# A change to a kernel

A Trainium2 kernel in Tile for eight cores. Each change is traced through the code before it is run; then its result is given, and at the end why.

## The reference

~~~python
import numpy as np
import jax
import jax.numpy as jnp
def _softmax(x, axis=-1):
    return jax.nn.softmax(x, axis=axis)
def _gelu(x):
    return jax.nn.gelu(x, approximate=True)
def _silu(x):
    return jax.nn.silu(x)
def _sigmoid(x):
    return jax.nn.sigmoid(x)
def _layernorm(x, axis=-1, eps=1e-05):
    m = jnp.mean(x, axis=axis, keepdims=True)
    v = jnp.var(x, axis=axis, keepdims=True)
    return (x - m) / jnp.sqrt(v + eps)
def _scatter_add(tgt, idx, src, axis=0):
    return tgt.at[idx].add(src)
def _segment_sum(src, seg, n):
    return jax.ops.segment_sum(src, seg, n)
kernel_name = 'mk_seq_postln_d1_jaxref_r8_d7400a'
def setup_float32(seed: int=0):
    np.random.seed(seed)
    _w = jnp.asarray
    def _L0_attn_setup():
        import jax, jax.numpy as jnp
        import numpy as np
        B, N, D, H = (8, 128, 128, 16)
        HD = D // H
        SCALE = HD ** (-0.5)
        key = jax.random.key(0)
        k1, k2, k3, k4, k5 = jax.random.split(key, 5)
        return {'x': jax.random.normal(k1, (B, N, D), dtype=jnp.float32), 'qkv_w': jax.random.normal(k2, (3 * D, D), dtype=jnp.float32) * 0.02, 'qkv_b': jax.random.normal(k3, (3 * D,), dtype=jnp.float32) * 0.02, 'fc_w': jax.random.normal(k4, (D, D), dtype=jnp.float32) * 0.02, 'fc_b': jax.random.normal(k5, (D,), dtype=jnp.float32) * 0.02}
    _L0_attn_in = _L0_attn_setup()
    def _L0_ffn_setup():
        import jax, jax.numpy as jnp
        import numpy as np
        D_IN, D_HID = (128, 512)
        def _ternary(key, shape):
            return jax.random.randint(key, shape, -1, 2).astype(jnp.float32)
        def _tlin(x, w, s):
            return jnp.einsum('bsi,oi->bso', x, w) * s
        key = jax.random.key(0)
        ks = jax.random.split(key, 12)
        inv = lambda fan: 1.0 / np.sqrt(fan).astype(np.float32)
        return {'x': jax.random.normal(ks[0], (4, 256, D_IN), dtype=jnp.float32), 'w1_w': _ternary(ks[1], (D_HID, D_IN)), 'w1_s': jax.random.uniform(ks[2], (D_HID,), dtype=jnp.float32) * inv(D_IN), 'w2_w': _ternary(ks[3], (D_HID, D_IN)), 'w2_s': jax.random.uniform(ks[4], (D_HID,), dtype=jnp.float32) * inv(D_IN), 'h1_w': _ternary(ks[5], (D_HID, D_HID)), 'h1_s': jax.random.uniform(ks[6], (D_HID,), dtype=jnp.float32) * inv(D_HID), 'h2_w': _ternary(ks[7], (D_HID, D_HID)), 'h2_s': jax.random.uniform(ks[8], (D_HID,), dtype=jnp.float32) * inv(D_HID), 'w3_w': _ternary(ks[9], (D_IN, D_HID)), 'w3_s': jax.random.uniform(ks[10], (D_IN,), dtype=jnp.float32) * inv(D_HID)}
    _L0_ffn_in = _L0_ffn_setup()
    _d = {'L0_attn_x': _L0_attn_in['x'], 'L0_attn_qkv_w': _L0_attn_in['qkv_w'], 'L0_attn_qkv_b': _L0_attn_in['qkv_b'], 'L0_attn_fc_w': _L0_attn_in['fc_w'], 'L0_attn_fc_b': _L0_attn_in['fc_b'], 'L0_ffn_w1_w': _L0_ffn_in['w1_w'], 'L0_ffn_w1_s': _L0_ffn_in['w1_s'], 'L0_ffn_w2_w': _L0_ffn_in['w2_w'], 'L0_ffn_w2_s': _L0_ffn_in['w2_s'], 'L0_ffn_h1_w': _L0_ffn_in['h1_w'], 'L0_ffn_h1_s': _L0_ffn_in['h1_s'], 'L0_ffn_h2_w': _L0_ffn_in['h2_w'], 'L0_ffn_h2_s': _L0_ffn_in['h2_s'], 'L0_ffn_w3_w': _L0_ffn_in['w3_w'], 'L0_ffn_w3_s': _L0_ffn_in['w3_s']}
    _x0 = _d['L0_attn_x']
    _d['L0_attn_x'] = jax.random.normal(jax.random.fold_in(jax.random.key(0), 1), (4, 512, 128), dtype=_x0.dtype)
    del _x0
    return _d
def reference_float32(L0_attn_x, L0_attn_qkv_w, L0_attn_qkv_b, L0_attn_fc_w, L0_attn_fc_b, L0_ffn_w1_w, L0_ffn_w1_s, L0_ffn_w2_w, L0_ffn_w2_s, L0_ffn_h1_w, L0_ffn_h1_s, L0_ffn_h2_w, L0_ffn_h2_s, L0_ffn_w3_w, L0_ffn_w3_s):
    def _L0_attn_ref(x, qkv_w, qkv_b, fc_w, fc_b):
        import jax, jax.numpy as jnp
        import numpy as np
        B, N, D, H = (8, 128, 128, 16)
        HD = D // H
        SCALE = HD ** (-0.5)
        b, n, d = x.shape
        qkv = (jnp.einsum('bnd,ed->bne', x, qkv_w) + qkv_b).reshape(b, n, H, 3 * HD)
        q, k, v = jnp.split(qkv, 3, axis=-1)
        q = q.transpose(0, 2, 1, 3)
        k = k.transpose(0, 2, 1, 3)
        v = v.transpose(0, 2, 1, 3)
        attn = jax.nn.softmax(jnp.einsum('bhqd,bhkd->bhqk', q, k) * SCALE, axis=-1)
        out = jnp.einsum('bhqk,bhkd->bhqd', attn, v)
        out = out.transpose(0, 2, 1, 3).reshape(b, n, d)
        return jnp.einsum('bnd,ed->bne', out, fc_w) + fc_b + x
    def _L0_ffn_ref(x, w1_w, w1_s, w2_w, w2_s, h1_w, h1_s, h2_w, h2_s, w3_w, w3_s):
        import jax, jax.numpy as jnp
        import numpy as np
        D_IN, D_HID = (128, 512)
        def _ternary(key, shape):
            return jax.random.randint(key, shape, -1, 2).astype(jnp.float32)
        def _tlin(x, w, s):
            return jnp.einsum('bsi,oi->bso', x, w) * s
        h = jax.nn.silu(_tlin(x, w1_w, w1_s)) * _tlin(x, w2_w, w2_s)
        h = jax.nn.gelu(_tlin(h, h1_w, h1_s), approximate=False)
        h = jax.nn.gelu(_tlin(h, h2_w, h2_s), approximate=False)
        return _tlin(h, w3_w, w3_s)
    x = L0_attn_x
    x = _layernorm(x + _L0_attn_ref(x, L0_attn_qkv_w, L0_attn_qkv_b, L0_attn_fc_w, L0_attn_fc_b), axis=-1)
    x = _layernorm(x + _L0_ffn_ref(x, L0_ffn_w1_w, L0_ffn_w1_s, L0_ffn_w2_w, L0_ffn_w2_s, L0_ffn_h1_w, L0_ffn_h1_s, L0_ffn_h2_w, L0_ffn_h2_s, L0_ffn_w3_w, L0_ffn_w3_s), axis=-1)
    return x
_drawn_inputs = setup_float32
def setup_float32(seed=0):
    import zlib
    import numpy as np
    out = dict(_drawn_inputs(seed))
    spreads = {}
    factors = {'L0_attn_qkv_w': 8.0,
     'L0_attn_qkv_b': 8.0,
     'L0_attn_fc_w': 8.0,
     'L0_attn_fc_b': 5.495,
     'L0_ffn_w1_w': 8.0,
     'L0_ffn_w1_s': 8.0,
     'L0_ffn_w2_w': 8.0,
     'L0_ffn_w2_s': 8.0,
     'L0_ffn_h1_w': 8.0,
     'L0_ffn_h1_s': 8.0,
     'L0_ffn_h2_w': 8.0,
     'L0_ffn_h2_s': 8.0,
     'L0_ffn_w3_w': 8.0,
     'L0_ffn_w3_s': 8.0}
    for name, (base, spread) in spreads.items():
        noise = np.random.default_rng([zlib.crc32(name.encode()), seed]).standard_normal(out[name].shape)
        drawn = base * np.exp(spread * noise) if base else spread * noise
        out[name] = jnp.asarray(drawn.astype(out[name].dtype))
    for name, factor in factors.items():
        out[name] = (out[name] * factor).astype(out[name].dtype)
    return out
def setup_inputs():
    return {k: jnp.asarray(v).astype(jnp.bfloat16) for k, v in setup_float32(0).items()}
def reference(**inputs):
    out = reference_float32(**{k: v.astype(jnp.float32) for k, v in inputs.items()})
    return jax.tree.map(lambda v: v.astype(jnp.bfloat16), out)
~~~

## The kernel

This version passes the check below.

~~~python
import contextlib
import math
import concourse.bass as bass
import concourse.tile as tile
from concourse import mybir
from concourse.libnrt import ArmIdentity
from concourse.kernels.custom_comms.operand import get_peer_info
AF = mybir.ActivationFunctionType
OP = mybir.AluOpType
AX = mybir.AxisListType
ENG = mybir.EngineType
F32 = mybir.dt.float32
BF = mybir.dt.bfloat16
SCALE = 8 ** -0.5
EPS = 1e-5
SHIFT = 70.0 / SCALE
ARMS = 128
GROW = 1.0234375
L_MIN = 1e-34
def input_shard_spec():
    batch = ("core_a", "core_b")
    spec = {"L0_attn_x": (batch, None, None)}
    for n in ("w1", "w2"):
        spec[f"L0_ffn_{n}_w"] = (batch, None)
        spec[f"L0_ffn_{n}_s"] = (batch,)
    for n in ("h1", "h2"):
        spec[f"L0_ffn_{n}_w"] = (batch, "hbm")
        spec[f"L0_ffn_{n}_s"] = (batch,)
    return spec
def _rank_addr(arm, r):
    want = arm.logical - arm.logical % 8 + r
    for k in range(ARMS):
        a = ArmIdentity(k, n=ARMS)
        if a.logical == want and a.pa.rid == arm.pa.rid:
            return a.pa
    raise ValueError(want)
def kernel(tc, ins, outs):
    nc = tc.nc
    out = outs[0]
    with tc.sbuf_pool(name="cst", bufs=1) as cst, tc.sbuf_pool(name="wrk", bufs=2) as wrk, \
            tc.sbuf_pool(name="pp", bufs=1) as pp, \
            tc.psum_pool(name="ps", bufs=2) as ps:
        order = {ENG.PE, ENG.Activation, ENG.DVE, ENG.Pool, ENG.SP}
        k = _Kernel(tc, nc, ins, cst, wrk, ps, pp)
        with contextlib.ExitStack() as spool:
            k.pss = spool.enter_context(tc.psum_pool(name="pss", bufs=2))
            with tc.manual_schedule(engines=order):
                k.start()
                k.front()
            with tc.manual_schedule(engines={ENG.Activation}):
                k.attend()
                spool.close()
                k.clear()
                with tc.collective(replica_groups=[list(range(8))], shared_outs=[k.every[:]], sems=1) as cc, \
                        tc.psum_pool(name="pst", bufs=4, reuse_waits="tile") as k.pst:
                    k.cc = cc
                    k.tail()
        o2 = out[:, :, :].rearrange("b (r p t) e -> p (b r) t e", r=2, p=128)
        nc.sync.dma_start(out=o2[:, 0], in_=k.mine[:])
        nc.sync.dma_start(out=o2[:, 1:8], in_=k.every[:, 1:8])
class _Kernel:
    def __init__(self, tc, nc, ins, cst, wrk, ps, pp):
        self.tc, self.nc, self.ins, self.cst, self.wrk, self.ps, self.pp = tc, nc, ins, cst, wrk, ps, pp
    def c(self, shape, name, dt=BF):
        return self.cst.tile(shape, dt, name=name)
    def ld(self, eng, shape, name, src):
        t = self.c(shape, name)
        eng.dma_start(out=t[:], in_=src)
        return t
    def start(self):
        nc, ins, g, v = self.nc, self.ins, self.nc.gpsimd, self.nc.vector
        self.hb = nc.tensor.partition_id() % 2
        x = ins["L0_attn_x"]
        self.xk = self.ld(nc.sync, [128, 2, 2, 128], "xk", x[0, :, :].rearrange("(h p t) d -> p h t d", h=2, p=128))
        self.wn = self.ld(nc.scalar, [96, 4, 128], "wn", ins["L0_attn_qkv_w"][:, :].rearrange("(c p) d -> p c d", p=96))
        nc.scalar.preload_act_table_set("natural_log_exp_and_others")
        col = lambda n: ins[n].rearrange("(p o) -> p o", p=128)
        self.brow0 = self.ld(nc.sync, [1, 384], "brow0", ins["L0_attn_qkv_b"].rearrange("(o e) -> o e", o=1))
        self.raw = self.c([128, 768], "raw")
        self.sraw = self.c([128, 4], "sraw")
        o = 0
        for i, n in enumerate(("w1", "w2", "h1", "h2")):
            w = ins[f"L0_ffn_{n}_w"]
            nc.sync.dma_start(out=self.raw[:, o:o + w.shape[1]], in_=w[:, :])
            o += w.shape[1]
        for i, n in enumerate(("w1", "w2", "h1", "h2")):
            nc.sync.dma_start(out=self.sraw[:, i:i + 1], in_=col(f"L0_ffn_{n}_s"))
        self.s3 = self.ld(nc.sync, [128, 1], "s3", col("L0_ffn_w3_s"))
        self.n3 = self.ld(nc.sync, [128, 512], "n3", ins["L0_ffn_w3_w"][:, :])
        self.vb = self.c([128, 128], "vb")
        self.fcb = self.c([128, 128], "fcb")
        vb = dict(out=self.vb[:, 0:1], in_=ins["L0_attn_qkv_b"].rearrange("(h s j) -> h j s", s=3, j=8)[:, :, 2])
        self.fcw = self.ld(nc.sync, [128, 128], "fcw", ins["L0_attn_fc_w"][:, :])
        self.zz = self.c([128, 512], "zz")
        v.memset(self.zz[:], 0.0)
        self.wTp = self.c([128, 2, 8, 32], "wTp")
        v.memset(self.wTp[:], 0.0)
        self.bpad = self.c([1, 8, 32], "bpad")
        v.memset(self.bpad[:], 0.0)
        v.memset(self.bpad[:, :, 16:18], -SHIFT)
        self.one1 = self.c([1, 128], "one1")
        v.memset(self.one1[:], 1.0)
        self.every = self.c([128, 8, 2, 128], "every")
        self.mine = self.c([128, 2, 128], "mine")
        self.x1T = self.c([128, 256], "x1T")
        self.r2 = [self.c([128, 2, 256], f"r2{i}") for i in range(2)]
        self.pt3 = [self.c([128, 1024], f"p{i}") for i in range(3)]
        self.ident = ident = self.c([128, 128], "ident")
        g.memset(ident[:], 0.0)
        hm = self.hm = self.c([128, 4, 2], "hm", F32)
        g.memset(hm[:], 1.0)
        spr = self.c([128, 4, 2], "spr", F32)
        g.memset(spr[:], 0.0)
        self.selN = self.c([128, 4, 32], "selN")
        g.memset(self.selN[:], 0.0)
        g.affine_select(out=ident[:], in_=ident[:], compare_op=OP.not_equal, fill=1.0, base=0,
                        pattern=[[-1, 128]], channel_multiplier=1)
        g.affine_select(out=hm[:], in_=hm[:], compare_op=OP.is_ge, fill=0.0, base=0,
                        pattern=[[-32, 4], [-8, 2]], channel_multiplier=1)
        g.affine_select(out=hm[:], in_=hm[:], compare_op=OP.is_ge, fill=0.0, base=7,
                        pattern=[[32, 4], [8, 2]], channel_multiplier=-1)
        g.affine_select(out=spr[:], in_=spr[:], compare_op=OP.not_equal, fill=1.0, base=-16,
                        pattern=[[-32, 4], [-1, 2]], channel_multiplier=1)
        g.tensor_scalar(self.selN[:, :, 16:18], hm[:], GROW, None, op0=OP.mult)
        self.tiny = self.c([128, 1], "tiny", F32)
        g.memset(self.tiny[:], 1e-30)
        self.eps = self.c([128, 1], "eps", F32)
        g.memset(self.eps[:], EPS)
        self.lm = self.c([128, 3], "lm", F32)
        self.lrow = self.c([128, 16, 9], "lrow")
        g.memset(self.lrow[:], 0.0)
        g.memset(self.lrow[0:1, :, 8:9], 1e-37)
        self.row01 = self.c([128, 128], "row01")
        g.memset(self.row01[:], 0.0)
        g.memset(self.row01[0:2], 1.0)
        self.nhalf = self.c([128, 1], "nhalf", F32)
        g.memset(self.nhalf[:], -0.5)
        self.vaug = self.c([128, 4, 16, 9], "vaug")
        g.memset(self.vaug[:, :, :, 8:9], 1.0)
        hs = self.c([128, 8], "hs")
        g.tensor_tensor(hs[:], hm[:].rearrange("p g j -> p (g j)"), spr[:].rearrange("p g j -> p (g j)"), op=OP.add)
        self.mk = self.c([128, 8, 128], "mk")
        g.tensor_copy(self.mk[:], hs[:].unsqueeze(2).to_broadcast([128, 8, 128]))
        self.kneg = self.c([128, 1], "kneg", F32)
        v.tensor_reduce(out=self.kneg[:], in_=spr[:].rearrange("p g j -> p (g j)"), axis=AX.X, op=OP.add, negate=True)
        for z in (self.vb, self.fcb):
            v.memset(z[:], 0.0)
        nc.sync.dma_start(**vb)
        nc.sync.dma_start(out=self.fcb[:, 0:1], in_=col("L0_attn_fc_b"))
    def dummy(self, k, n=256):
        for _ in range(k):
            self.nc.tensor.matmul(self.dm[:, 0:n], lhsT=self.zz[:, 0:128], rhs=self.zz[:, 0:n], start=True, stop=True)
    def front(self):
        nc, ps, wrk, v, a, pe = self.nc, self.ps, self.wrk, self.nc.vector, self.nc.scalar, self.nc.tensor
        ident, wTp, vaug = self.ident, self.wTp, self.vaug
        self.dmk = None
        self.sp, self.pt, self.o, self.ab, self.on, self.y, self.oT, self.x1, self.dg = {}, {}, {}, {}, {}, {}, {}, {}, {}
        self.th, self.u, self.bs, self.g, self.r1, self.h = {}, {}, {}, {}, {}, {}
        self.dm = ps.tile([128, 512], F32, name="dm", tag="o")
        pe.matmul(self.dm[:, 0:256], lhsT=self.zz[:, 0:128], rhs=self.zz[:, bass.ds(self.hb * 256, 256)], start=True, stop=True)
        self.dummy(3)
        xp = ps.tile([128, 512], BF, name="xp", tag="m")
        for i in range(4):
            pe.transpose(xp[:, i * 128:(i + 1) * 128], self.xk[:, i // 2, i % 2, :], ident[:])
        self.xT = xT = self.c([128, 576], "xT")
        v.memset(xT[:, 512:576], 0.0)
        v.tensor_copy(xT[:, 0:512], xp[:])
        a.copy(self.bpad[:, :, 0:16].rearrange("o h (a j) -> o h a j", a=2),
               self.brow0[:].rearrange("o (h a s j) -> o s h a j", a=2, s=3, j=8)[:, 0])
        wp = [ps.tile([128, 192], BF, name="wp0", tag="m"), self.pss.tile([128, 192], BF, name="wp1", tag="s")]
        for i in range(4):
            pe.transpose(wp[i // 2][:, 96 * (i % 2):96 * (i % 2) + 96], self.wn[:, i, :], ident[0:96, 0:96])
        qp0 = ps.tile([128, 258], F32, name="qp0", tag="o")
        for i in range(2):
            pe.matmul(qp0[:, 256 + i:257 + i], lhsT=self.bpad[:, 4 * i:4 * i + 4].rearrange("o g r -> o (g r)"),
                      rhs=self.one1[:, 0:1], start=True, stop=True)
        wpv = [w[:].rearrange("d (h a s j) -> d s h a j", a=2, s=3, j=8) for w in wp]
        wto = lambda q, i: wTp[:, q, 4 * i:4 * i + 4, 0:16].rearrange("d h (a j) -> d h a j", a=2)
        v.tensor_copy(wto(1, 0), wpv[0][:, 1])
        a.copy(wto(0, 0), wpv[0][:, 0])
        v.tensor_copy(wto(1, 1), wpv[1][:, 1])
        v.tensor_copy(wto(0, 1), wpv[1][:, 0])
        bcol = self.bcol = self.c([128, 2], "bcol", F32)
        v.tensor_copy(bcol[:], qp0[:, 256:258])
        wTv = self.c([128, 128], "wTv")
        for i in range(2):
            a.copy(wTv[:, 64 * i:64 * i + 64].rearrange("d (h j) -> d h j", j=8),
                   wp[i][:].rearrange("d (h s j) -> d s h j", s=3, j=8)[:, 2])
        kT = self.kT = [self.c([128, 512], f"kT{i}") for i in range(2)]
        qm = self.qm = [[self.c([128, 2, 4, 128], f"qm{i}{t}") for t in range(2)] for i in range(2)]
        selN = self.selN[:].rearrange("p g r -> p (g r)")
        def projk(i, dst):
            pe.matmul(dst, lhsT=wTp[:, 1, 4 * i:4 * i + 4].rearrange("d g r -> d (g r)"), rhs=xT[:, 0:512], start=True, stop=True)
        def projq(i, dst):
            pe.matmul(dst, lhsT=wTp[:, 0, 4 * i:4 * i + 4].rearrange("d g r -> d (g r)"),
                      rhs=xT[:, bass.ds(self.hb * 256, 256)], start=True, stop=True)
        def qfin(i, t, src, ct):
            xq = wrk.tile([128, 128], BF, name=f"xq{i}{t}", tag="xq")
            if i == 0:
                v.scalar_tensor_tensor(out=xq[:], in0=src, scalar=bcol[:, 0:1], in1=ct, op0=OP.add, op1=OP.add)
            else:
                v.tensor_tensor(xq[:], src, ct, op=OP.add)
            for hq in range(2):
                v.tensor_tensor(qm[i][t][:, hq], xq[:].unsqueeze(1).to_broadcast([128, 4, 128]),
                                self.mk[:, 4 * hq:4 * hq + 4], op=OP.mult)
        qsq = [self.c([128, 256], f"qsq{i}") for i in range(2)]
        ksq = [self.c([128, 512], f"ksq{i}") for i in range(2)]
        k2 = [self.c([128, 1], f"k2{i}", F32) for i in range(2)]
        kp = self.pss.tile([128, 2, 512], F32, name="kp", tag="s")
        projk(0, kp[:, 0])
        projq(0, qp0[:, 0:256])
        vp = self.pss.tile([128, 2, 512], F32, name="vp", tag="s")
        projk(1, vp[:, 1])
        kn = ps.tile([128, 512], F32, name="kn0", tag="m")
        for w in (slice(0, 256), slice(256, 512)):
            a.activation(ksq[0][:, w], kp[:, 0, w], AF.Square)
            pe.matmul(kn[:, w], lhsT=selN, rhs=ksq[0][:, w], start=True, stop=True)
        a.activation(qsq[0][:], qp0[:, 0:256], AF.Square, bias=bcol[:, 0:1])
        a.activation(kT[0][:], kp[:, 0], AF.Identity, bias=self.kneg[:])
        qn0 = ps.tile([128, 256], F32, name="qn0", tag="m")
        pe.matmul(qn0[:], lhsT=selN, rhs=qsq[0][:], start=True, stop=True)
        v.tensor_reduce(out=k2[0][:], in_=kn[:], axis=AX.X, op=OP.max)
        v.tensor_scalar(kT[1][:], vp[:, 1], self.kneg[:], None, op0=OP.add)
        qp1 = ps.tile([128, 256], F32, name="qp1", tag="m")
        projq(1, qp1[:])
        self.dummy(2)
        for kt in range(4):
            pe.matmul(vp[:, 0, kt * 128:(kt + 1) * 128], lhsT=xT[:, kt * 128:(kt + 1) * 128], rhs=wTv[:], start=True, stop=True)
        lq = [self.c([128, 128], f"lq{t}", F32) for t in range(2)]
        ct = [self.c([128, 128], f"ct{t}") for t in range(2)]
        for t in range(2):
            a.activation(lq[t][:], qn0[:, 128 * t:128 * t + 128], AF.Ln, bias=self.tiny[:], scale=k2[0][:])
            a.activation(ct[t][:], lq[t][:], AF.Exp, scale=0.5)
        a.copy(vaug[:, :, :, 0:8], vp[:, 0].rearrange("p (k h j) -> p k h j", k=4, j=8))
        a.activation(ksq[1][:], kT[1][:], AF.Square)
        self.consts2()
        self.dummy(2)
        self.wprep()
        qfin(0, 0, qp0[:, 0:128], ct[0][:])
        self.S(0)
        self.S(1)
        self.oinit(0)
        self.wevac()
        qs1 = self.c([128, 256], "qs1", F32)
        v.tensor_scalar(qs1[:], qp1[:], bcol[:, 1:2], None, op0=OP.add)
        v.tensor_tensor(qsq[1][:], qs1[:], qs1[:], op=OP.mult)
        kn1 = ps.tile([128, 512], F32, name="kn1", tag="m")
        pe.matmul(kn1[:], lhsT=selN, rhs=ksq[1][:], start=True, stop=True)
        qn1 = ps.tile([128, 256], F32, name="qn1", tag="m")
        pe.matmul(qn1[:], lhsT=selN, rhs=qsq[1][:], start=True, stop=True)
        v.tensor_reduce(out=k2[1][:], in_=kn1[:], axis=AX.X, op=OP.max)
        qk1 = self.c([128, 256], "qk1", F32)
        v.tensor_scalar(qk1[:], qn1[:], k2[1][:], 1e-30, op0=OP.mult, op1=OP.add)
        qfin(0, 1, qp0[:, 128:256], ct[1][:])
        self.share()
        self.attend = lambda: self._attend(locals_)
        locals_ = dict(qfin=qfin, qk1=qk1, qs1=qs1)
    def _attend(self, d):
        ps, v, a, pe = self.ps, self.nc.vector, self.nc.scalar, self.nc.tensor
        qfin, qk1, qs1 = (d[n] for n in "qfin qk1 qs1".split())
        ct1 = self.c([128, 256], "ct1")
        def guard_s1():
            a.activation(qk1[:], qk1[:], AF.Ln)
            a.activation(ct1[:], qk1[:], AF.Exp, scale=0.5)
        def qfin1(t):
            return lambda: qfin(1, t, qs1[:, 128 * t:128 * t + 128], ct1[:, 128 * t:128 * t + 128])
        acts = {2: guard_s1}
        def bias():
            self.bprep()
            qfin1(1)()
            self.bevac()
        def ys():
            self.yalloc()
            self.ypre()
        fill = {
            1: [self.fcprep], 2: [bias], 3: [qfin1(0), self.w3prep], 6: [ys],
            7: [lambda: self.norm(1), lambda: self.low(1)], 8: [lambda: self.onT(1)],
            9: [lambda: self.fc(1), lambda: self.stats(1)], 10: [lambda: self.diag(1, self.rs)],
            11: [lambda: self.norm(0), lambda: self.x1t(1), lambda: self.low(0)],
            12: [lambda: self.keep(1)], 14: [lambda: self.keep(2), lambda: self.x1t(0)],
        }
        pre = {12: [lambda: self.onT(0)]}
        first = {11: [lambda: self.AV(11)], 13: [lambda: self.fc(0), lambda: self.ln1(0)]}
        with self.tc.manual_schedule(engines={ENG.PE, ENG.Activation, ENG.DVE, ENG.Pool}):
            for n in range(16):
                self.EX(n)
                if n in acts:
                    acts[n]()
                for f in first.get(n, []):
                    f()
                if n + 2 < 16:
                    self.S(n + 2)
                for f in pre.get(n, []):
                    f()
                if n < 15 and n != 11:
                    self.AV(n)
                for f in fill.get(n, []):
                    f()
    def tail(self):
        nc = self.nc
        nc.scalar.preload_act_table_set("gelu_and_others")
        with self.tc.manual_schedule(engines={ENG.PE, ENG.Activation, ENG.DVE, ENG.Pool}):
            self._tail()
        self.redo()
        self.send()
    def _tail(self):
        A, B = 0, 1
        nc = self.nc
        self.AV(15)
        self.norm(2)
        self.low(2)
        self.la(A)
        self.lb(A)
        self.tp[2] = self.dmk[:, 448:512]
        nc.vector.tensor_copy(self.bs[A][:, 0:1], self.part(A, 0, self.ab[A][1]))
        self.onT(2)
        self.fc(2)
        self.tanh(A, 0), self.prod1(A, 0), self.tanh(A, 2), self.prod1(A, 2)
        self.side(A, 2), self.side(A, 3)
        self.prod2(A, 0), self.prod2(A, 2)
        self.tanh(A, 1)
        self.stats(2)
        self.tanh(A, 3), self.side(A, 1)
        self.ycopy(2)
        self.diag(2, self.rs)
        self.prod1(A, 1), self.prod1(A, 3), self.prod2(A, 1), self.prod2(A, 3)
        self.keep(1)
        for k in 0, 2, 1:
            self.hl(A, "h1", (k,))
        self.x1t(2, evac=False)
        nc.scalar.copy(self.x1T[:, self.col[2]], self.xtp[2])
        self.hl(A, "h1", (3,))
        self.flag()
        self.la(B), self.lb(B)
        self.gelu(A, "h1", (0, 1))
        self.tanh(B, 0), self.tanh(B, 1)
        self.gelu(A, "h1", (2, 4))
        self.prod1(B, 0), self.prod1(B, 1), self.prod2(B, 0), self.prod2(B, 1)
        for k in 0, 1, 2:
            self.hl(A, "h2", (k,))
        self.flag2()
        self.hl(B, "h1", (0, 1)), self.hl(B, "h1", (2, 3))
        self.gelu(B, "h1")
        self.hl(A, "h2", (3,))
        self.hl(B, "h2", (0, 1)), self.hl(B, "h2", (2, 3))
        self.gelu(A, "h2"), self.gelu(B, "h2")
        self.count()
        f = [self.fin(0), self.fin(1)]
        self.ln2(f)
    def clear(self):
        e = self.every[:].rearrange("p r t d -> p (r t d)")
        self.nc.gpsimd.tensor_scalar(e[:, 0:512], self.allw[:, 7, 0:512], 0.0, None, op0=OP.mult)
        for w in range(1, 4):
            self.nc.gpsimd.tensor_copy(e[:, 512 * w:512 * w + 512], e[:, 0:512])
    def flag(self):
        nc, wrk = self.nc, self.wrk
        lm = wrk.tile([128, 1], F32, name="lmin", tag="lmin")
        nc.vector.tensor_reduce(out=lm[:], in_=self.lm[:], axis=AX.X, op=OP.min)
        self.ok = wrk.tile([128, 1], BF, name="ok", tag="ok")
        nc.vector.tensor_scalar(self.ok[:], lm[:], L_MIN, None, op0=OP.is_ge)
    def flag2(self):
        nc = self.nc
        nc.tensor.matmul(self.cp, lhsT=self.ones[:], rhs=self.ok[:], start=True, stop=True)
        self.cnt = self.wrk.tile([1, 1], mybir.dt.int32, name="cnt", tag="cnt")
        nc.vector.tensor_copy(self.cnt[:], self.cp[0:1])
    def count(self):
        engines = [ENG.PE, ENG.Activation, ENG.DVE, ENG.Pool]
        self.good = self.nc.values_load(self.cnt[0:1, 0:1], engines=engines, min_val=0, max_val=128)
    def redo(self):
        tc, nc, wrk = self.tc, self.nc, self.wrk
        mine2 = self.c([128, 2, 128], "mine2")
        with tc.If(self.good < 128):
            for t in range(3):
                self.exact(t)
                self.norm(t, paired=False)
            self.yalloc()
            self.ypre()
            for t in range(3):
                self.onT(t, paired=False)
                self.fc(t)
                self.lnx(t, self.y[t], "a")
                self.diag(t, self.rx, 1.0)
                x1 = wrk.tile([128, 128], BF, name=f"xx1{t}", tag="ys")
                nc.vector.tensor_copy(x1[:], self.y[t][:, 0:128])
                self.x1[t] = x1[:]
                self.x1t(t)
            for t in range(2):
                self.la(t), self.lb(t)
                for fn in self.tanh, self.side, self.prod1, self.prod2:
                    for i in range(len(self.parts[t])):
                        if t == 0 or fn != self.side:
                            fn(t, i)
                for name in "h1", "h2":
                    self.hl(t, name, (0, 1)), self.hl(t, name, (2, 3))
                    self.gelu(t, name)
            for t in range(2):
                f = self.fin(t)
                self.lnx(t, f, "b")
                nc.vector.tensor_scalar(mine2[:, t], f[:, 0:128], self.rx[:], None, op0=OP.mult)
            nc.gpsimd.tensor_copy(self.mine[:], mine2[:])
    def lnx(self, t, y, nm):
        nc, wrk = self.nc, self.wrk
        j2 = wrk.tile([128, 130], BF, name=f"xj{nm}{t}", tag="j2")
        y = y[:, 0:min(130, y.shape[1])]
        self.rx = wrk.tile([128, 1], F32, name=f"rx{nm}{t}", tag="rs")
        nc.scalar.activation(j2[:, 0:y.shape[1]], y, AF.Square, scale=128 ** -0.5, accum_out=self.rx[:])
        nc.scalar.activation(self.rx[:], self.rx[:], AF.Ln)
        nc.scalar.activation(self.rx[:], self.rx[:], AF.Exp, scale=-0.5)
    def exact(self, t):
        nc, wrk, pe, v = self.nc, self.wrk, self.nc.tensor, self.nc.vector
        o = self.ps.tile([128, 512], F32, name=f"xo{t}", tag="o")
        ov = self.o[t] = o[:, 0:144].rearrange("p (h j) -> p h j", j=9)
        for st in range(2):
            qp = self.ps.tile([128, 128], F32, name=f"xqp{t}{st}", tag="m")
            pe.matmul(qp[:], lhsT=self.wTp[:, 0, 4 * st:4 * st + 4].rearrange("d g r -> d (g r)"),
                      rhs=self.xT[:, bass.ds(self.hb * 256 + self.off[t], 128)], start=True, stop=True)
            qs = wrk.tile([128, 128], BF, name=f"xqs{t}{st}", tag="xqs")
            v.tensor_scalar(qs[:], qp[:], self.bcol[:, st:st + 1], SCALE, op0=OP.add, op1=OP.mult)
            qh = wrk.tile([128, 8, 128], BF, name=f"xqh{t}{st}", tag="xqh")
            v.tensor_tensor(qh[:], qs[:].unsqueeze(1).to_broadcast([128, 8, 128]),
                            self.hm[:].rearrange("p g j -> p (g j)").unsqueeze(2).to_broadcast([128, 8, 128]), op=OP.mult)
            for i in range(0, 8, 2):
                nm = wrk.tile([128, 2], F32, name=f"xm{t}{st}{i}", tag="xm")
                p = wrk.tile([128, 2, 512], BF, name=f"xp{t}{st}{i}", tag="xp")
                tp = self.pst.tile([128, 2, 4, 128], BF, name=f"xt{t}{st}{i}", tag="t")
                pT = wrk.tile([128, 2, 4, 128], BF, name=f"xpT{t}{st}{i}", tag="xpT")
                for j in range(2):
                    s = self.pst.tile([128, 512], F32, name=f"xs{t}{st}{i}{j}", tag="t")
                    pe.matmul(s[:], lhsT=qh[:, i + j], rhs=self.kT[st][:], start=True, stop=True)
                    v.tensor_reduce(out=nm[:, j:j + 1], in_=s[:], axis=AX.X, op=OP.max, negate=True)
                    nc.scalar.activation(p[:, j], s[:], AF.Exp, bias=nm[:, j:j + 1])
                    for k in range(4):
                        pe.transpose(tp[:, j, k], p[:, j, 128 * k:128 * k + 128], self.ident[:])
                v.tensor_copy(pT[:], tp[:])
                for j in range(2):
                    h = 8 * st + i + j
                    for k in range(4):
                        pe.matmul(ov[:, h], lhsT=pT[:, j, k], rhs=self.vaug[:, k, h], start=(k == 0 and h == 0),
                                  stop=(k == 3), skip_group_check=True)
    @staticmethod
    def bf(val):
        m, e = math.frexp(val)
        return math.ldexp(round(m * 256) / 256, e)
    def consts2(self):
        g, s = self.nc.gpsimd, self
        s.cen = s.c([128, 128], "cen")
        g.tensor_scalar(s.cen[:], s.ident[:], 1.0 / 128, None, op0=OP.subtract)
        s.cen2 = s.c([128, 130], "cen2")
        g.memset(s.cen2[:, 128:130], 0.0)
        g.tensor_scalar(s.cen2[:, 0:128], s.cen[:], 2.0, None, op0=OP.mult)
        s.wt = {}
        f = s.c([128, 4], "sf", F32)
        g.tensor_copy(f[:], s.sraw[:])
        s.ws = s.c([128, 768], "ws")
        for i, (lo, hi) in enumerate(((0, 128), (128, 256), (256, 512), (512, 768))):
            g.tensor_scalar(s.ws[:, lo:hi], s.raw[:, lo:hi], f[:, i:i + 1], 0.5 if i == 1 else 1.0, op0=OP.mult, op1=OP.mult)
        f3 = s.c([128, 1], "sf3", F32)
        g.tensor_copy(f3[:], s.s3[:])
        s.w3s = s.c([128, 512], "ws3")
        g.tensor_scalar(s.w3s[:], s.n3[:], f3[:], None, op0=OP.mult)
        s.brow = s.c([128, 130], "brow")
        g.memset(s.brow[:, 128:130], 0.0)
        for c, val in ((128, (64 * EPS) ** 0.5), (129, -(64 * EPS) ** 0.5)):
            hi = s.bf(val)
            g.memset(s.brow[0:2, c:c + 1], val - hi)
            g.memset(s.brow[0:1, c:c + 1], hi)
        s.ones = s.c([128, 128], "ones")
        g.memset(s.ones[:], 1.0)
        s.dup = s.c([128, 64], "dup")
        g.tensor_tensor(s.dup[:], s.ident[:, 0:64], s.ident[:, 64:128], op=OP.add)
        s.onz = [s.c([128, 16, 8], f"onz{i}") for i in range(2)]
        s.oTz = [s.c([128, 128], f"oTz{i}") for i in range(2)]
        for z in s.onz + s.oTz:
            g.memset(z[:], 0.0)
    def wprep(self):
        nc = self.nc
        p = self.ps.tile([128, 5, 128], BF, name="pw", tag="m")
        nc.tensor.transpose(p[:, 0], self.ws[:, bass.ds(self.hb * 128, 128)], self.ident[:])
        for i in range(4):
            nc.tensor.transpose(p[:, 1 + i], self.ws[:, 256 + 128 * i:384 + 128 * i], self.ident[:])
        self.myw = self.c([128, 640], "myw")
        self.pw = p
    def wevac(self):
        self.nc.vector.tensor_copy(self.myw[:], self.pw[:].rearrange("p i f -> p (i f)"))
    def share(self):
        tc = self.tc
        self.allw = self.c([128, 8, 640], "allw")
        with tc.collective(replica_groups=[list(range(8))], shared_outs=[self.allw[:]], sems=1) as cc:
            cc.remote_dma_broadcast_einops(self.allw[:], self.myw[:], remote_sem=cc.sems[0], repeat="R p f -> S p R f")
            cc.wait_inc(cc.sems[0], 16, acquire=[self.allw[:]])
    def w12(self, i, c):
        return self.allw[:, 2 * c + i, 0:128]
    def wh(self, name, k, c):
        o = (128 if name == "h1" else 384) + 128 * (k % 2)
        return self.allw[:, 2 * c + k // 2, o:o + 128]
    off = (0, 128, 192)
    col = (slice(0, 128), slice(128, 192), slice(192, 256))
    batch = (slice(0, 192), slice(192, 256))
    chunks = [(t, st, h, k) for t, st, hs in ((0, 0, 2), (1, 0, 1), (1, 1, 1), (0, 1, 2), (2, 0, 1), (2, 1, 1))
              for h in range(hs) for k in (0, 1)]
    def S(self, n):
        t, st, hq, kp = self.chunks[n]
        sp = self.sp[n] = self.pss.tile([128, 1024], F32, name=f"s{n}", tag="s")
        qm = self.qm[st]
        for kk in range(2):
            k0 = (2 * kp + kk) * 128
            dst = sp[:, 512 * kk:512 * kk + 512]
            if t == 0:
                rhs = qm[0][:, hq]
                dst = dst.rearrange("p (h q) -> p h q", h=4)
            else:
                o = self.off[t] - 128
                rhs = qm[1][:].rearrange("p a g q -> p (a g) q")[:, :, o:o + 64]
                dst = dst.rearrange("p (h q) -> p h q", h=8)
            self.nc.tensor.matmul(dst, lhsT=self.kT[st][:, k0:k0 + 128], rhs=rhs, start=True, stop=True)
    def EX(self, n):
        self.pt[n] = self.pt3[n % 3]
        self.nc.scalar.activation(self.pt[n][:], self.sp[n][:], AF.Exp, scale=SCALE)
    def oinit(self, t):
        n = 2 if t else 1
        o = self.ps.tile([128, 512], F32, name=f"o{t}", tag="o")[:, 0:144 * n]
        self.nc.tensor.matmul(o.rearrange("p (t h j) -> p t h j", t=n, j=9), lhsT=self.row01[:],
                              rhs=self.lrow[:].unsqueeze(1).to_broadcast([128, n, 16, 9]), start=True, stop=False, skip_group_check=True)
        for i in range(n):
            self.o[t + i] = o[:, 144 * i:144 * i + 144].rearrange("p (h j) -> p h j", j=9)
    def keep(self, k):
        if self.dmk is None:
            self.dmk = self.ps.tile([128, 512], F32, name="dmk", tag="o")
        for _ in range(k):
            self.nc.tensor.matmul(self.dmk[:, 0:448], lhsT=self.zz[:, 0:128], rhs=self.zz[:, 0:448], start=True, stop=True)
    def AV(self, n):
        t, st, hq, kp = self.chunks[n]
        if t not in self.o:
            self.oinit(t)
        ov = self.o[t]
        step = 2 if t else 1
        for kk in range(2):
            for i in range(4):
                h = 8 * st + 4 * hq + step * i
                kt = 2 * kp + kk
                q0 = 512 * kk + 128 * i
                self.nc.tensor.matmul(ov[:, h:h + step], lhsT=self.pt[n][:, q0:q0 + 128], rhs=self.vaug[:, kt, h:h + step],
                                      start=False, stop=(kt == 3), skip_group_check=True)
    def fcprep(self):
        nc, ps = self.nc, self.ps
        fp = ps.tile([128, 128], F32, name="fp", tag="m")
        nc.tensor.matmul(fp[:], lhsT=self.fcw[:], rhs=self.cen[:], start=True, stop=True)
        fcT = self.wt["fc"] = self.c([128, 128], "fcT")
        nc.vector.tensor_copy(fcT[:], fp[:])
    def bprep(self):
        nc, ps = self.nc, self.ps
        bp = ps.tile([128, 128], F32, name="bp", tag="m")
        nc.tensor.matmul(bp[:], lhsT=self.vb[:], rhs=self.wt["fc"][:], start=True, stop=False)
        nc.tensor.matmul(bp[:], lhsT=self.fcb[:], rhs=self.cen[:], start=False, stop=True)
        self.bp = bp
    def bevac(self):
        self.nc.vector.tensor_copy(self.brow[:, 0:128], self.bp[:])
    def w3prep(self):
        nc = self.nc
        p = self.ps.tile([128, 4, 128], F32, name="p3", tag="m")
        w3 = self.w3s
        for k in range(4):
            nc.tensor.matmul(p[:, k], lhsT=w3[:, 128 * k:128 * k + 128], rhs=self.cen[:], start=True, stop=True)
        w = self.wt["3"] = self.c([128, 4, 128], "T3")
        nc.vector.tensor_copy(w[:], p[:])
    def norm(self, t, paired=True):
        nc, wrk = self.nc, self.wrk
        ov = self.o[t]
        rc = wrk.tile([128, 16, 1], F32, name=f"rc{t}", tag="rc")
        nc.vector.reciprocal(rc[:], ov[:, :, 8:9])
        if t and paired:
            on = self.on[t] = self.onz[t - 1]
            for i in range(2):
                r = slice(64 * i, 64 * i + 64)
                nc.vector.tensor_tensor(on[r, i::2], ov[r, i::2, 0:8], rc[r, i::2].to_broadcast([64, 8, 8]), op=OP.mult)
        else:
            on = self.on[t] = wrk.tile([128, 16, 8], BF, name=f"on{t}", tag=f"on{t}")
            nc.vector.tensor_tensor(on[:], ov[:, :, 0:8], rc[:].to_broadcast([128, 16, 8]), op=OP.mult)
    def low(self, t):
        ov = self.o[t]
        self.nc.vector.tensor_reduce(out=self.lm[:, t:t + 1], in_=ov[:, :, 8], axis=AX.X, op=OP.min)
    def yalloc(self):
        yb = self.yb = self.ps.tile([128, 512], F32, name="y", tag="m")
        self.y = {t: yb[:, 130 * t:130 * t + 130] for t in range(3)}
        sc = self.ps.tile([128, 512], F32, name="scr", tag="m")
        self.cp = sc[:, 0:1]
        self.tp = {0: sc[:, 0:128], 1: sc[:, 256:320], 2: sc[:, 384:448]}
        self.xtp = {0: sc[:, 128:256], 1: sc[:, 320:384], 2: sc[:, 448:512]}
    def ypre(self):
        mm = self.nc.tensor.matmul
        yb = self.yb[:, 0:390].rearrange("p (t e) -> p t e", t=3)
        mm(yb, lhsT=self.row01[:], rhs=self.brow[:].unsqueeze(1).to_broadcast([128, 3, 130]), start=True, stop=False,
           skip_group_check=True)
        for t in range(3):
            mm(self.y[t], lhsT=self.xT[:, bass.ds(self.hb * 256 + self.off[t], 128)], rhs=self.cen2[:],
               start=False, stop=False, skip_group_check=True)
    def onT(self, t, paired=True, evac=True):
        nc, wrk, tp = self.nc, self.wrk, self.tp[t]
        on = self.on[t][:].rearrange("p h j -> p (h j)")
        oT = self.oT[t] = self.oTz[t - 1] if t else wrk.tile([128, 128], BF, name=f"oT{t}", tag="oT")
        w = 64 if t else 128
        nc.tensor.matmul(tp, lhsT=on, rhs=self.dup[:] if t and paired else self.ident[:, 0:w], start=True, stop=True)
        self.oTe = lambda: nc.vector.tensor_copy(oT[:, 0:w], tp)
        if evac:
            self.oTe()
    def fc(self, t):
        self.nc.tensor.matmul(self.y[t][:, 0:128], lhsT=self.oT[t][:], rhs=self.wt["fc"][:], start=False, stop=True, skip_group_check=True)
    def rstd(self, t, y, nm):
        wrk = self.wrk
        ss = wrk.tile([128, 1], F32, name=f"ss{nm}{t}", tag="ss")
        self.square(y, ss[:])
        return self.pow(t, ss[:], nm)
    def ycopy(self, t):
        ys = self.wrk.tile([128, 128], BF, name=f"ys{t}", tag="ys")
        self.nc.scalar.copy(ys[:], self.y[t][:, 0:128])
        self.x1[t] = ys[:]
    def pow(self, t, ss, nm):
        rs = self.wrk.tile([128, 1], F32, name=f"rs{nm}{t}", tag="rs")
        self.nc.gpsimd.tensor_tensor(rs[:], ss, self.nhalf[:], op=OP.pow)
        return rs
    def diag(self, t, rs, gain=(128 / 130) ** 0.5):
        dg = self.dg[t] = self.wrk.tile([128, 128], BF, name=f"dg{t}", tag="dg")
        if t < 2:
            self.nc.vector.tensor_scalar(dg[:], self.ident[:], rs[:], gain, op0=OP.mult, op1=OP.mult)
        else:
            self.nc.gpsimd.tensor_scalar(dg[:, 0:64], self.ident[:, 0:64], rs[:], None, op0=OP.mult)
    def stats(self, t):
        nc, wrk = self.nc, self.wrk
        if t < 2:
            st = wrk.tile([128, 6], F32, name=f"st{t}", tag="st")
            nc.vector.bn_stats(st[:], self.y[t])
            mv = wrk.tile([128, 2], F32, name=f"mv{t}", tag="mv")
            nc.vector.bn_aggr(mv[:], st[:])
            self.rs = self.pow(t, mv[:, 1:2], "a")
            ys = wrk.tile([128, 128], BF, name=f"ys{t}", tag="ys")
            nc.vector.tensor_copy(ys[:], self.y[t][:, 0:128])
            self.x1[t] = ys[:]
        else:
            self.rs = self.rstd(t, self.y[t], "a")
    def ln1(self, t):
        self.stats(t)
        self.diag(t, self.rs)
    def x1t(self, t, evac=True):
        nc, tp, w = self.nc, self.xtp[t], 64 if t else 128
        nc.tensor.matmul(tp, lhsT=self.x1[t], rhs=self.dg[t][:, 0:w], start=True, stop=True)
        if evac:
            self.x1e(t)
    def x1e(self, t):
        self.nc.vector.tensor_copy(self.x1T[:, self.col[t]], self.xtp[t])
    parts = ([(k, k + 1) for k in range(4)], [(0, 2), (2, 4)])
    def la(self, t):
        w = self.batch[t].stop - self.batch[t].start
        if t == 0:
            a = [self.pst.tile([128, 2, w], F32, name=f"a{t}{hf}", tag="t") for hf in range(2)]
            b = [self.pst.tile([128, 2, w], F32, name=f"b{t}{hf}", tag="t") for hf in range(2)]
            b = [x[:] for x in b]
        else:
            a = [self.pst.tile([128, 2, w], F32, name=f"a{t}{hf}", tag="t") for hf in range(2)]
            b = self.ps.tile([128, 4, w], F32, name=f"b{t}", tag="m")
            b = [b[:, 0:2], b[:, 2:4]]
        self.ab[t] = a, b, w
        new = lambda n, dt: self.wrk.tile([128, 4, w], dt, name=f"{n}{t}", tag=f"{n}{t}")
        self.th[t] = new("th", F32)
        self.u[t], self.bs[t], self.g[t], self.r1[t] = (new(n, BF) for n in ("u", "bs", "g", "r1"))
        self.l12(t, 0, a)
    def lb(self, t):
        self.l12(t, 1, self.ab[t][1])
    def l12(self, t, i, dst):
        for k in range(4):
            self.nc.tensor.matmul(dst[k // 2][:, k % 2], lhsT=self.w12(i, k), rhs=self.x1T[:, self.batch[t]], start=True, stop=True)
    def part(self, t, i, p=None):
        lo, hi = self.parts[t][i]
        if p is None:
            return slice(lo, hi)
        return p[lo // 2][:, lo % 2:lo % 2 + hi - lo]
    def tanh(self, t, i):
        self.nc.scalar.activation(self.th[t][:, self.part(t, i)], self.part(t, i, self.ab[t][0]), AF.Tanh, scale=0.5)
    def side(self, t, i):
        self.nc.scalar.copy(self.bs[t][:, self.part(t, i)], self.part(t, i, self.ab[t][1]))
    def prod1(self, t, i):
        s = self.part(t, i)
        self.nc.vector.scalar_tensor_tensor(out=self.u[t][:, s], in0=self.th[t][:, s], scalar=1.0, in1=self.part(t, i, self.ab[t][0]),
                                            op0=OP.add, op1=OP.mult)
    def prod2(self, t, i):
        s = self.part(t, i)
        b = self.bs[t][:, s] if t == 0 else self.part(t, i, self.ab[t][1])
        self.nc.vector.tensor_tensor(self.g[t][:, s], self.u[t][:, s], b, op=OP.mult)
    def hl(self, t, name, ks):
        if 0 in ks:
            w = self.batch[t].stop - self.batch[t].start
            pools = ((self.ps, "o"),) * 2 if (t, name) == (0, "h1") else ((self.pst, "t"),) * 2
            self.h[t, name] = [p.tile([128, 2, w], F32, name=f"h{name}{t}{hf}", tag=g) for hf, (p, g) in enumerate(pools)]
        src = self.g[t] if name == "h1" else self.r1[t]
        for hf in range(2):
            for k in ks:
                for c in range(2):
                    self.nc.tensor.matmul(self.h[t, name][hf][:, c], lhsT=self.wh(name, k, 2 * hf + c), rhs=src[:, k],
                                          start=(k == 0 and c == 0), stop=(k == 3), skip_group_check=True)
    def gelu(self, t, name, cuts=(0, 2, 4)):
        spans = [(0, 1), (1, 2)] if cuts == (0, 1) else list(zip(cuts, cuts[1:]))
        for lo, hi in spans:
            dst = self.r1[t][:, lo:hi] if name == "h1" else self.r2[lo // 2][:, lo % 2:lo % 2 + hi - lo, self.batch[t]]
            self.nc.scalar.activation(dst, self.h[t, name][lo // 2][:, lo % 2:lo % 2 + hi - lo], AF.Gelu)
    def fin(self, t):
        nc = self.nc
        tok = slice(128 * t, 128 * t + 128)
        f = self.ps.tile([128, 129], F32, name=f"f{t}", tag="o")
        nc.vector.memset(f[:, 128:129], (128 * EPS) ** 0.5)
        nc.tensor.matmul(f[:, 0:128], lhsT=self.x1T[:, tok], rhs=self.cen[:], start=True, stop=False)
        for k in range(4):
            nc.tensor.matmul(f[:, 0:128], lhsT=self.r2[k // 2][:, k % 2, tok], rhs=self.wt["3"][:, k], start=False, stop=(k == 3))
        return f
    def ln2(self, f):
        nc, wrk = self.nc, self.wrk
        ss = wrk.tile([128, 2], F32, name="ssb", tag="ssb")
        rs = wrk.tile([128, 2], F32, name="rsb", tag="rsb")
        for t in range(2):
            self.square(f[t][:], ss[:, t:t + 1])
        nc.gpsimd.tensor_tensor(rs[:], ss[:], self.nhalf[:].to_broadcast([128, 2]), op=OP.pow)
        nc.vector.tensor_scalar(self.mine[:, 0], f[0][:, 0:128], rs[:, 0:1], None, op0=OP.mult)
        nc.scalar.activation(self.mine[:, 1], f[1][:, 0:128], AF.Copy, scale=rs[:, 1:2])
    def square(self, y, ss):
        j = self.wrk.tile([128, 130], BF, name="jsq", tag="j2")
        self.nc.scalar.activation(j[:, 0:y.shape[1]], y, AF.Square, scale=128 ** -0.5, accum_out=ss)
    def send(self):
        tc, cc, every, mine = self.tc, self.cc, self.every, self.mine
        for arm in tc.SwitchCoreId([ENG.Pool], n=ARMS):
            r = arm.logical % 8
            if r != 0:
                pi = get_peer_info(arm.pa, _rank_addr(arm, 0))
                cc.remote_dma(every[:, r], mine[:], remote_sem=cc.sems[0], pid=pi.peer_pid,
                              routing_id=pi.peer_routing_id, dma_engine_mask=pi.peer_dma_mask)
            else:
                tot = sum(bin(get_peer_info(_rank_addr(arm, k), arm.pa).peer_dma_mask).count("1") for k in range(1, 8))
                cc.wait_entry_barrier(synchronizes=[every[:]])
                cc.wait_inc(cc.sems[0], tot, acquire=[every[:]])
~~~

## The check

Each version is built for the chip and then run in the instruction-level simulator with its race detector on. The run must end, and the outputs must be finite and agree with the reference within bounds. A version can fail by a data race, a semaphore race, a deadlock, NaN or inf, wrong values, a read of memory that it has not written, or a refusal by the build. The simulator fills memory that was never written with NaN and refuses most reads of bytes that still belong to an earlier tile. Tile gives a tile its slot at its first write; tiles of one tag take their slots in the order in which the code first writes them, while other ready work may be reordered; a deadlock over slots is found when the kernel is built. The race detector takes semaphore waits and drains, with what follows from them, as order. Queue order serves between TensorE's matmuls and transposes, except in the row-tile case below; on another engine it does not order a compute instruction's write after an earlier compute instruction's read, whatever the distance. It also counts as data races, when nothing orders them, two engines on one PSUM bank and 32-partition quadrant, reads included; two matmuls from different row tiles of one tiling mode into one bank and quadrant; and two Pool instructions in which different Q7 cores both read or both write the same 16 partitions, the cores being counted from each operand's start partition. A wait on an engine's compute instruction covers its earlier compute instructions. Most reads of SBUF or PSUM bytes last written under another tensor's name are refused, padding included.

## Change 1, to the kernel above

~~~diff
--- before.py
+++ after.py
@@ -275,24 +275,22 @@
         fill = {
             1: [self.fcprep], 2: [bias], 3: [qfin1(0), self.w3prep], 6: [ys],
             7: [lambda: self.norm(1), lambda: self.low(1)], 8: [lambda: self.onT(1)],
-            9: [lambda: self.fc(1), lambda: self.stats(1)], 10: [lambda: self.diag(1, self.rs)],
-            11: [lambda: self.norm(0), lambda: self.x1t(1), lambda: self.low(0)],
+            9: [lambda: self.fc(1), lambda: self.norm(0, cut=(0, 12)), lambda: self.stats(1)], 10: [lambda: self.diag(1, self.rs)],
+            11: [lambda: self.norm(0, cut=(12, 16)), lambda: self.x1t(1), lambda: self.low(0)],
             12: [lambda: self.keep(1)], 14: [lambda: self.keep(2), lambda: self.x1t(0)],
         }
-        pre = {12: [lambda: self.onT(0)]}
-        first = {11: [lambda: self.AV(11)], 13: [lambda: self.fc(0), lambda: self.ln1(0)]}
+        pre = {12: [lambda: self.onT(0)], 13: [lambda: self.ln1(0)]}
+        mid = {13: lambda: self.fc(0)}
         with self.tc.manual_schedule(engines={ENG.PE, ENG.Activation, ENG.DVE, ENG.Pool}):
             for n in range(16):
                 self.EX(n)
                 if n in acts:
                     acts[n]()
-                for f in first.get(n, []):
-                    f()
                 if n + 2 < 16:
-                    self.S(n + 2)
+                    self.S(n + 2, mid.get(n))
                 for f in pre.get(n, []):
                     f()
-                if n < 15 and n != 11:
+                if n < 15:
                     self.AV(n)
                 for f in fill.get(n, []):
                     f()
@@ -309,11 +307,12 @@
         self.AV(15)
         self.norm(2)
         self.low(2)
-        self.la(A)
-        self.lb(A)
+        self.la(A, early=(0, 1))
         self.tp[2] = self.dmk[:, 448:512]
         nc.vector.tensor_copy(self.bs[A][:, 0:1], self.part(A, 0, self.ab[A][1]))
+        self.lb(A, (2,))
         self.onT(2)
+        self.lb(A, (3,))
         self.fc(2)
         self.tanh(A, 0), self.prod1(A, 0), self.tanh(A, 2), self.prod1(A, 2)
         self.side(A, 2), self.side(A, 3)
@@ -498,12 +497,14 @@
     batch = (slice(0, 192), slice(192, 256))
     chunks = [(t, st, h, k) for t, st, hs in ((0, 0, 2), (1, 0, 1), (1, 1, 1), (0, 1, 2), (2, 0, 1), (2, 1, 1))
               for h in range(hs) for k in (0, 1)]
-    def S(self, n):
+    def S(self, n, mid=None):
         t, st, hq, kp = self.chunks[n]
         sp = self.sp[n] = self.pss.tile([128, 1024], F32, name=f"s{n}", tag="s")
         qm = self.qm[st]
         for kk in range(2):
             k0 = (2 * kp + kk) * 128
+            if kk == 1 and mid:
+                mid()
             dst = sp[:, 512 * kk:512 * kk + 512]
             if t == 0:
                 rhs = qm[0][:, hq]
@@ -563,19 +564,21 @@
             nc.tensor.matmul(p[:, k], lhsT=w3[:, 128 * k:128 * k + 128], rhs=self.cen[:], start=True, stop=True)
         w = self.wt["3"] = self.c([128, 4, 128], "T3")
         nc.vector.tensor_copy(w[:], p[:])
-    def norm(self, t, paired=True):
+    def norm(self, t, paired=True, cut=(0, 16)):
         nc, wrk = self.nc, self.wrk
         ov = self.o[t]
-        rc = wrk.tile([128, 16, 1], F32, name=f"rc{t}", tag="rc")
-        nc.vector.reciprocal(rc[:], ov[:, :, 8:9])
+        lo, hi = cut
+        rc = wrk.tile([128, 16, 1], F32, name=f"rc{t}{lo}", tag="rc")
+        nc.vector.reciprocal(rc[:, lo:hi], ov[:, lo:hi, 8:9])
         if t and paired:
             on = self.on[t] = self.onz[t - 1]
             for i in range(2):
                 r = slice(64 * i, 64 * i + 64)
                 nc.vector.tensor_tensor(on[r, i::2], ov[r, i::2, 0:8], rc[r, i::2].to_broadcast([64, 8, 8]), op=OP.mult)
         else:
-            on = self.on[t] = wrk.tile([128, 16, 8], BF, name=f"on{t}", tag=f"on{t}")
-            nc.vector.tensor_tensor(on[:], ov[:, :, 0:8], rc[:].to_broadcast([128, 16, 8]), op=OP.mult)
+            if lo == 0:
+                self.on[t] = wrk.tile([128, 16, 8], BF, name=f"on{t}", tag=f"on{t}")
+            nc.vector.tensor_tensor(self.on[t][:, lo:hi], ov[:, lo:hi, 0:8], rc[:, lo:hi].to_broadcast([128, hi - lo, 8]), op=OP.mult)
     def low(self, t):
         ov = self.o[t]
         self.nc.vector.tensor_reduce(out=self.lm[:, t:t + 1], in_=ov[:, :, 8], axis=AX.X, op=OP.min)
@@ -648,7 +651,7 @@
     def x1e(self, t):
         self.nc.vector.tensor_copy(self.x1T[:, self.col[t]], self.xtp[t])
     parts = ([(k, k + 1) for k in range(4)], [(0, 2), (2, 4)])
-    def la(self, t):
+    def la(self, t, early=()):
         w = self.batch[t].stop - self.batch[t].start
         if t == 0:
             a = [self.pst.tile([128, 2, w], F32, name=f"a{t}{hf}", tag="t") for hf in range(2)]
@@ -662,11 +665,12 @@
         new = lambda n, dt: self.wrk.tile([128, 4, w], dt, name=f"{n}{t}", tag=f"{n}{t}")
         self.th[t] = new("th", F32)
         self.u[t], self.bs[t], self.g[t], self.r1[t] = (new(n, BF) for n in ("u", "bs", "g", "r1"))
+        self.l12(t, 1, b, early)
         self.l12(t, 0, a)
-    def lb(self, t):
-        self.l12(t, 1, self.ab[t][1])
-    def l12(self, t, i, dst):
-        for k in range(4):
+    def lb(self, t, ks=range(4)):
+        self.l12(t, 1, self.ab[t][1], ks)
+    def l12(self, t, i, dst, ks=range(4)):
+        for k in ks:
             self.nc.tensor.matmul(dst[k // 2][:, k % 2], lhsT=self.w12(i, k), rhs=self.x1T[:, self.batch[t]], start=True, stop=True)
     def part(self, t, i, p=None):
         lo, hi = self.parts[t][i]
~~~

### Trace

1. The hunks, in order.
- `fill[9]` gains `norm(0, cut=(0, 12))` between `fc(1)` and `stats(1)`, and `fill[11]` uses `cut=(12, 16)`. These touch PSUM `o0` (tag "o") and SBUF tags "rc" and "on0".
- `first` is removed. `AV(11)` moves behind `S(13)`, `ln1(0)` becomes `pre[13]`, and `fc(0)` becomes `mid[13]`, inside `S(15)`.
- `_tail` calls `la(A, early=(0, 1))`, then copies, then `lb(A, (2,))`, `onT(2)`, `lb(A, (3,))`. This touches `pst` tag "t" (4 slots).
- `S` takes `mid`. `norm` takes `cut`, with names `rc{t}{lo}`.
- `la`, `lb` and `l12` take lists of k.

2. Are heads 0..11 finished when `norm(0, cut=(0, 12))` runs? Expanding `chunks`: n=0,1 are (0,0,0,·), n=2,3 are (0,0,1,·), n=4,5 are (1,0,0,·), n=6,7 are (1,1,0,·), n=8,9 are (0,1,0,·), n=10,11 are (0,1,1,·), n=12,13 are (2,0,0,·), and n=14,15 are (2,1,0,·). For t=0, `h = 8*st + 4*hq + i`, so heads 0-3 end at n=1, 4-7 at n=3, 8-11 at n=9 and 12-15 at n=11. The fill at n=9 follows `self.AV(9)`, whose kt=3 matmuls carry stop. Heads 0..11 are final, and the first cut reads exactly `ov[:, 0:12]`. The fill at 11 follows `AV(11)`, because the condition is now plain `n < 15`; heads 12..15 are final there. `low(0)`, which reads all 16 denominators, also comes after it.

3. Does the DVE read of `o0` collide with `AV(10)`, which writes columns 108:144 of the same bank? The Trainium skill's PSUM page makes two engines in one bank and quadrant an error even at disjoint columns. The accesses belong to one tile, `o0`, and same-bank pairs of two engines within a tensor are serialized. So DVE waits for `AV(9)` and `AV(10)` waits for DVE. That costs time but is ordered. DVE's norm needs only earlier PE work, so no cycle forms. Reading mid-group is allowed on the hardware. `AV(10)` uses start=False, and the DVE read leaves `has_written` untouched, so its sums stay right.

4. Shapes in `norm`: `rc[:, 0:12]` is [128,12,1], matching `ov[:, 0:12, 8:9]`, and the broadcast is to [128, 12, 8]. The second cut gives [128,4,1] and [128, 4, 8]. Is anything unwritten read? The second `rc` tile (`rc012`) is written at 12:16 only and read at 12:16 only. `self.on[0]` is created only for lo == 0, gets 0:12 at n=9 and 12:16 at n=11, and is read whole by `onT(0)` in `pre[12]`. Both parts precede that. For t=1 and t=2 the cut is (0,16), so the strided `rc[r, i::2]` reads bytes that the full reciprocal wrote. In `redo`, `norm(t, paired=False)` has lo=0 and allocates afresh. Tag "rc" has 2 slots: `rc10` (n=7), `rc00` (n=9), `rc012` (n=11), `rc20` (tail), each dead at the end of its own call.

5. `self.rs` is evaluated late by a lambda. `stats(1)` at n=9 sets it, `diag(1, self.rs)` at n=10 reads it, and the new norm never assigns it. `ln1(0)` at n=13 sets and uses it inside one call.

6. Slot tags under the moved `AV(11)`. At n=11 the order is now `EX(11)`, `S(13)`, `AV(11)`. `S(13)` takes the slot of `s11`, released by `EX(11)`, which is already issued on ScalarE. `pt3[11%3]=pt3[2]` is next written by `EX(14)`, well after `AV(11)`. Tag "o" holds `o0` and `o1`; `dmk` is first written by `keep(1)` in `fill[12]`, after `low(0)`, the last reader of `o0`. No wait runs backwards.

7. n=13: `EX(13)`; `S(15)` with kk=0; then `fc(0)`; then kk=1; then `ln1(0)`; then `AV(13)`. Does `fc(0)` inside `S(15)` disturb a sum? The S matmuls are each start=True, stop=True in their own banks of `s15` (kk=0 columns 0:512, kk=1 columns 512:1024, 2 KiB each). `fc(0)` writes `y[0][:, 0:128]` with start=False in bank `y`, seeded by `ypre` at n=6, and no start=True has hit that bank since. Its operand `oT[0]` was evacuated in `pre[12]`. `ln1(0)` then reads `y[0]` after `fc(0)` in program order, and `dg[0]` is ready for `x1t(0)` in `fill[14]`. `S(14)` at n=12 receives `mid.get(12)`, which is None. That is sound.

8. Tail, first writes in tag "t". Before the change: a0, a1, b0, b1. Now `l12(0, 1, b, (0, 1))` writes b0 (`dst[0][:, 0]` and `dst[0][:, 1]`), then a0 and a1, then b1 by k=2. Four tiles meet four slots, so none has to wait for another. These banks come from the closed `pss`, holding `s14` and `s15`. Could b0 land on `s15` while `EX(15)` reads it? `AV(15)` precedes on PE and reads `pt[15]`, so it waited for `EX(15)`, and with it the earlier ScalarE instructions. That closes it for any slot mapping.

9. Is each b part written before it is read? The DVE copy into `bs[A][:, 0:1]` reads `p[0][:, 0:1]`, i.e. b0 k=0, written in `la`. `side(A,2)` and `side(A,3)` read b1 at 0 and 1, written by `lb(A,(2,))` and `lb(A,(3,))`, both before them. `side(A,1)` reads b0 at 1, written early. All four k are covered once: 0 and 1, then 2, then 3. Does k=3 with start=True harm k=2 in b1's bank? It clears bits, not data, and nothing accumulates there later. The two parts use 2 × 192 × 4 = 1536 B of 2048.

10. `onT(2)` now sits between the two b1 matmuls and writes `dmk[:, 448:512]`, another bank. `self.tp[2]` is still assigned before it. The DVE copy reads b0 while PE writes b1: different banks. The right operand `x1T[:, 0:192]` comes from `x1t(1)` (n=11) and `x1t(0)` (n=14); the later `x1T` write in `_tail` goes to columns 192:256.

11. Other callers. `la(B)` has early=(), so the added `l12` loop runs zero times; its `b` is already a pair of slices. For t=0, `b = [x[:] for x in b]` is sliced before the early call. In `redo`, `la(t), lb(t)` write a then b over all four k. The names `early`, `ks`, `cut` and `mid` are defined everywhere they are used, and `first` has no remaining use.

12. Weighing: no operand changes engine or memory kind, and no arithmetic order changes within any sum. The riskiest new access is the DVE read of `o0` heads 0..11 between `AV(9)` and `AV(10)`. It is closed by the same-tile bank dependency and by `fill[9]` running after `self.AV(9)`. Next is the first-write order of b0, closed by `AV(15)` waiting for `EX(15)`. The forecast is a pass.

Verdict before the run: it passes the check (chance of passing: 91 in 100).

### Result

The version passed the check.

## Why change 1 passed

A near version gave wrong values:

~~~text
AssertionError: relative error 2.431685e-01 > 2e-2
assert 0.2431685273821903 < 0.02
~~~

From that version to this one:

~~~diff
--- before.py
+++ after.py
@@ -291,5 +291,5 @@
                 for f in pre.get(n, []):
                     f()
-                if n < 15 and n != 11:
+                if n < 15:
                     self.AV(n)
                 for f in fill.get(n, []):
~~~

The easiest place to break was chunk 11. The old loop skipped it in the general call (`n != 11`) because `first[11]` issued `self.AV(11)` itself. This change deletes `first`, so the general call must take it over, and `if n < 15:` does that. Chunk 11 is `(0, 1, 1, 1)`: for the first 128 queries it adds key tiles 2 and 3 to heads 12..15, numerator and denominator alike.

The near version kept `n < 15 and n != 11` while everything else was as here. Nothing issued `AV(11)`, so `norm(0, cut=(12, 16))` divided sums over key tiles 0 and 1 only: a softmax over 256 of 512 keys. `oinit` and `AV(10)` had written those columns, so nothing was unwritten, and the result is finite. That fits a relative error of 0.243 against 2e-2 with no race or NaN reported. The denominator is likely still far above `L_MIN`, so `redo` would not repair it.

Here `AV(9)` completes heads 8..11 before the first cut, and `AV(11)` completes 12..15 before the second cut and `low(0)`. The deciding rule comes from the code: each chunk's product must be issued once before its heads are normalized. The simulator's pass leaves timing on a chip not run.

The trace in hindsight. The forecast was right. Step 2 decided it: it expanded `chunks`, found that heads 12-15 end at n=11, and tied `AV(11)` to the condition being "now plain `n < 15`". That is the very line on which the near version differs. The recounted numbers hold: columns 108:144, 1536 of 2048 bytes, four tiles for four slots, `pt3[2]` next written by `EX(14)`. The pass settles, for the simulator, the mid-group read of `o0` in step 3, the slot order in steps 6 and 8, and `fc(0)` between the two halves of `S(15)` in step 7.

To carry over. When a special-cased call is removed from a software-pipelined loop, check that the guard that skipped it in the general path goes too, and count every chunk's accumulation once before the step that normalizes its heads.
